# A change to a kernel

A Trainium2 kernel in raw Bass. Each change is traced through the code before it is run; then its result is given, and at the end why.

## The inputs

From the reference program:

~~~python
kernel_name = 'mk_gnn_ffn_d1_gnn_r8_b8a4d5'
~~~

The reference program's inputs, by name, type and shape:

~~~text
x: float32 [1250, 768]
src: int32 [41250]
dst: int32 [41250]
L0_gnn_W1: float32 [768, 768]
L0_gnn_att_src1: float32 [768]
L0_gnn_att_dst1: float32 [768]
L0_gnn_b1: float32 [768]
L0_gnn_W2: float32 [768, 768]
L0_gnn_att_src2: float32 [768]
L0_gnn_att_dst2: float32 [768]
L0_gnn_b2: float32 [768]
L0_ffn_Wqkv: float32 [768, 2304]
L0_ffn_Wproj: float32 [768, 768]
L0_ffn_Wrouter: float32 [768, 8]
L0_ffn_W1: float32 [8, 768, 384]
L0_ffn_W2: float32 [8, 384, 768]
L0_ffn_ln1_g: float32 [768]
L0_ffn_ln1_b: float32 [768]
L0_ffn_ln2_g: float32 [768]
L0_ffn_ln2_b: float32 [768]
~~~

## The kernel

This version passes the check below. Parts that the changes do not touch are left out, as marked.

~~~python
import numpy as np
import concourse.bass as bass
from concourse import mybir
from contextlib import ExitStack
N = 1250
P = 125
T = N // P
D = 768
KD = D // 128
HALF = D // 2
EDGES = 41250
H = 12
HD = D // H
NE = 8
# ... lines 15 to 25 left out
BANK = 512
S = 128
TILES = (2 * N + NE * (S - 1)) // S
# ... lines 29 to 67 left out
        self.eng, self.sem, self.base, self.turn, self.n = eng, sem, 0, 0, 0
# ... lines 69 to 74 left out
        self.base, self.n, self.turn, self.per = self.base + self.n, 0, i * per, per
    def end(self, turns):
        assert self.n == self.per, (self.n, self.per)
        self.base, self.n, self.turn = self.base + turns * self.per, 0, 0
def build(nc, x, src, dst, gw1, gas1, gad1, gb1, gw2, gas2, gad2, gb2,
# ... lines 80 to 91 left out
    def put(name, shape, dt, at=None):
# ... lines 93 to 100 left out
    ident = put("ident", [128, 128], f32)
# ... lines 102 to 104 left out
    stat = put("stat", [P, 2, 8], f32)
# ... lines 106 to 119 left out
    lg2 = put("lg2", [P, 2, N], f32)
# ... lines 121 to 127 left out
    hhi = put("hhi", [P, T, D], f32r)
    wall = put("wall", [128, KD, D], f32, at=HAT)
    HLO = top[0]
    hlo = put("hlo", [P, T, D], f32r)
# ... lines 132 to 135 left out
    WAT = top[0]
# ... lines 137 to 139 left out
    pthi = put("pthi", [P, 2, N], f32r, at=WAT)
    ptlo = put("ptlo", [P, 2, N], f32r, at=put.end)
# ... lines 142 to 266 left out
    xhi = put("xhi", [128, KD, S], f32r, at=put.end)
    xlo = put("xlo", [128, KD, S], f32r, at=put.end)
# ... lines 269 to 279 left out
    with ctx:
        ps = ctx.enter_context(nc.psum_tensor("ps", [128, 8 * BANK], f32))
        sems = {}
        def sem(name):
            if name not in sems:
                sems[name] = ctx.enter_context(nc.semaphore(name))
            return sems[name]
        def bank(b, rows=128, cols=BANK):
            return ps[0:rows, b * BANK:b * BANK + cols]
        def two(b, rows, cols):
            return ps[0:rows, b * BANK:(b + 2) * BANK].rearrange("p (a c) -> p a c", a=2)[:, :, 0:cols]
# ... lines 291 to 298 left out
        def halves(ap):
            return ap.rearrange("p (a c) -> p a c", a=2)
# ... lines 301 to 318 left out
        def split_act(act, n, stage, hi, chunks=range(KD)):
            for k in chunks:
                act.wait_ge(sem(f"w_in{k % 2}"), 16 * (KD // 2 * n + k // 2 + 1))
                act.activation(hi[:, k, :], stage[:, k % 2, :], ACT.Copy).then_inc(sem("w_hi"), 1)
# ... lines 323 to 327 left out
        def transposes2(pe, t):
            u = t % 2
            if t == 0:
                pe.wait_ge(sem("agg_lo"), T + 1)
# ... lines 332 to 338 left out
        def product2(pe, t):
# ... lines 340 to 343 left out
            else:
                pe.wait_ge(sem("tile_yfree"), T + t + 1)
            if t == 0:
                pe.wait_ge(sem("w_lo"), 2 * KD)
            for h in range(2):
                for k in range(KD):
                    last = three(pe, bank(4 + 2 * u + h, P, HALF), txhi2[:, u, k * P:(k + 1) * P], txlo2[:, u, k * P:(k + 1) * P],
                                 whi2[:, k, h * HALF:(h + 1) * HALF], wlo2[:, k, h * HALF:(h + 1) * HALF], k == 0, k == KD - 1)
# ... lines 352 to 357 left out
        def higher2(act, t):
            act.wait_ge(sem("tile_raw"), T + t + 3)
            act.wait_ge(sem("tile_y"), T + t + 1)
            act.activation(halves(txhi2[:, t % 2, :]), two(0, 128, 3 * P), ACT.Copy).then_inc(sem("tile_hi"), 1)
        def result2(act, t):
            act.wait_ge(sem("tile_y"), T + t + 3)
            act.wait_ge(sem("agg_sum"), T + 2)
            act.activation(halves(hhi[:, t, :]), two(4 + 2 * (t % 2), P, HALF), ACT.Copy).then_inc(sem("tile_yhi"), 1)
# ... lines 366 to 371 left out
        def lower2(dve, t):
            dve.wait_ge(sem("tile_hi"), T + t + 1)
            dve.tensor_tensor(halves(txlo2[:, t % 2, :]), two(0, 128, 3 * P), halves(txhi2[:, t % 2, :]).bitcast(f32),
                              ALU.subtract).then_inc(sem("tile_lo"), 1)
        def scores2(dve, t):
            y = two(4 + 2 * (t % 2), P, HALF)
# ... lines 378 to 380 left out
            dve.wait_ge(sem("tile_yfree"), T + t + 2)
            for a, col in ((0, es), (1, ed)):
                dve.wait_ge(sem("scored"), 2 * T + 2 * t + a)
                if t == T - 1 and a == 0:
                    dve.wait_ge(sem(f"g1_out{t % 2}"), 16 * (T // 2))
                dve.scalar_tensor_tensor(halves(tin[:, 1, :] if t == T - 1 else esb[:, 0:D]), y, 1.0, halves(att[:, a, :]),
                                         ALU.mult, ALU.mult, accum_out=col[:, t:t + 1]).then_inc(sem("scored"), 1)
                if t == T - 1 and a == 0:
# ... lines 389 to 395 stand in the diff
            dve.tensor_tensor(diag1[:, a * P:b * P].rearrange("p (t c) -> p t c", t=b - a),
                              ident[0:P, 0:P].rearrange("p (o c) -> p o c", o=1).broadcast_to([P, b - a, P]),
                              es[:, a:b].rearrange("p (t o) -> p t o", o=1).broadcast_to([P, b - a, P]), ALU.mult)\
                .then_inc(sem("agg_diag"), 1)
# ... lines 400 to 402 left out
        def broadcast2_pe(pe):
            pe.wait_ge(sem("agg_diag"), 3)
            for b, c in ((0, 500), (1, 500), (2, 125)):
                last = pe.matmul(bank(b, P, c), ones[:, 0:P], diag1[:, 500 * b:500 * b + c], start=True, stop=True)
            last.then_inc(sem("agg_esb_raw"), 1)
            pe.wait_ge(sem("agg_diag"), 4)
            pe.matmul(bank(3, P, 125), ones[:, 0:P], diag1[:, 1125:N], start=True, stop=True)\
                .then_inc(sem("agg_esb_raw"), 1)
        def broadcast2_act(act):
            act.wait_ge(sem("agg_esb_raw"), 3)
            act.activation(halves(esb[:, 0:1000]), two(0, P, 500), ACT.Copy).then_inc(sem("agg_esb"), 1)
            act.activation(esb[:, 1000:1125], bank(2, P, 125), ACT.Copy).then_inc(sem("agg_esb"), 1)
            act.wait_ge(sem("agg_esb_raw"), 4)
            act.activation(esb[:, 1125:N], bank(3, P, 125), ACT.Copy).then_inc(sem("agg_esb"), 1)
# ... lines 417 to 424 left out
        def v_turn(pe, t):
            if t < 2:
                pe.wait_ge(sem("agg_lo"), 2 * T + 1)
# ... lines 428 to 430 left out
            for k in range(KD):
                at = (t % 2 * 2 + k // 3) * BANK + k % 3 * P
                last = pe.transpose(ps[:, at:at + P], vtin[:, t % 3, k * 128:(k + 1) * 128], ident[0:P, 0:P])
            last.then_inc(sem("tile_raw"), 1)
        def v_half(pe, t, h):
# ... lines 436 to 438 left out
            if h == 0:
# ... lines 440 to 442 left out
                else:
                    pe.wait_ge(sem("tile_yfree"), 2 * T + t + 1)
# ... lines 445 to 449 left out
        def v_higher(act, t):
            act.wait_ge(sem("tile_raw"), 2 * T + t + 3)
            act.activation(xthi[:, :, t * P:(t + 1) * P].rearrange("p (a k) c -> p a k c", a=2),
                           two(t % 2 * 2, 128, 3 * P).rearrange("p a (k c) -> p a k c", k=3), ACT.Copy).then_inc(sem("tile_hi"), 1)
        def v_out(act, t):
            act.wait_ge(sem("tile_y"), 2 * T + t + 3)
            act.activation(val[:, :, t, :].rearrange("p (a r) c -> p a r c", a=2),
                           two(4 + 2 * (t % 2), P, HALF).rearrange("p a (r c) -> p a r c", c=128), ACT.Copy)\
                .then_inc(sem("tile_yfree"), 1)
        def v_lower(dve, t):
            dve.wait_ge(sem("tile_hi"), 2 * T + t + 1)
            dve.tensor_tensor(xtlo[:, :, t * P:(t + 1) * P].rearrange("p (a k) c -> p a k c", a=2),
                              two(t % 2 * 2, 128, 3 * P).rearrange("p a (k c) -> p a k c", k=3),
                              xthi[:, :, t * P:(t + 1) * P].rearrange("p (a k) c -> p a k c", a=2).bitcast(f32),
                              ALU.subtract).then_inc(sem("tile_lo"), 1)
# ... lines 465 to 476 left out
        def diagonal1(dve, a, b):
            dve.wait_ge(sem("scored"), 2 * b - 1)
            dve.tensor_tensor(diag0[:, a * P:b * P].rearrange("p (t c) -> p t c", t=b - a),
                              ident[0:P, 0:P].rearrange("p (o c) -> p o c", o=1).broadcast_to([P, b - a, P]),
                              es[:, a:b].rearrange("p (t o) -> p t o", o=1).broadcast_to([P, b - a, P]), ALU.mult)\
                .then_inc(sem("agg_diag"), 1)
        def broadcast1_pe(pe, pieces, n):
            pe.wait_ge(sem("agg_diag"), n)
            for b, at, c in pieces:
                last = pe.matmul(bank(b, P, c), ones[:, 0:P], diag0[:, at:at + c], start=True, stop=True)
            last.then_inc(sem("agg_esb_raw"), 1)
        def turned(pe, n, t, u):
            pe.wait_ge(sem("agg_w"), t + (T * n + 1))
            pe.wait_ge(sem("agg_lo"), t + (T * n + 1))
            for s in range(T):
# ... lines 492 to 502 stand in the diff
            if i == 2 * T - 1:
                last.then_inc(sem("agg_sum"), 1)
        def agg_pe(pe, n):
# ... lines 506 to 512 stand in the diff
            with pe.Fori(0, T // 2 - 1) as i:
                turned(pe, n, 2 * i + 2, 0)
                sums(2 * i + 1, 1)
                turned(pe, n, 2 * i + 3, 1)
# ... lines 517 to 519 left out
        def nine_act(act):
            act.wait_ge(sem("agg_esb_raw"), 1)
            act.activation(halves(esb[:, 0:1000]), two(4, P, 500), ACT.Copy).then_inc(sem("agg_esb"), 1)
            act.activation(esb[:, 1000:1125], bank(0, P, 125), ACT.Copy).then_inc(sem("agg_esb"), 1)
        def last_act(act):
            act.wait_ge(sem("agg_esb_raw"), 2)
            act.activation(esb[:, 1125:N], bank(1, P, 125), ACT.Copy).then_inc(sem("agg_esb"), 1)
        def sloped(act, n, t):
            act.wait_ge(sem("agg_raw"), t + (T * n + 1))
            act.activation(lg2[:, t % 2, :], esb[:, :], ACT.Identity, scale=SLOPE, bias=ed02[:, t:t + 1])\
                .then_inc(sem("agg_sl"), 1)
        def exponential(act, n, t):
            act.wait_ge(sem("agg_l"), t + (T * n + 1))
            act.activation(lg2[:, t % 2, :], lg2[:, t % 2, :], ACT.Exp, bias=zsum[:, t % 2, 0:1]).then_inc(sem("agg_e"), 1)
        def higher(act, n, t):
            act.wait_ge(sem("agg_raw"), t + (T * n + 3))
            act.wait_ge(sem("agg_sum"), t + (T * n + 1))
            act.activation(halves(pthi[:, t % 2, 0:1000]), two(0, P, 500), ACT.Copy).then_inc(sem("agg_hi"), 1)
            act.activation(pthi[:, t % 2, 1000:N], bank(2, P, 250), ACT.Copy).then_inc(sem("agg_hi"), 1)
        def distant(act, n, t):
# ... lines 540 to 543 left out
            act.activation(far[:, t % FARS, :], cnt[:, t, 0:N], ACT.Relu, scale=-FAR, bias=viol[0:P, 2:3]).then_inc(sem("far_ready"), 1)
        def agg_act(act, n, root, rows, after):
            act.wait_ge(sem("agg_esb"), 3 * n + 3)
            sloped(act, n, 0)
            sloped(act, n, 1)
            exponential(act, n, 0)
# ... lines 550 to 556 stand in the diff
                if 0 < k < T:
                    higher(act, n, k)
                if k + 2 < T:
                    sloped(act, n, k + 2)
# ... lines 561 to 564 left out
        def far_max(dve, order, n, t):
            dve.wait_ge(sem("far_ready"), T * n + t + 1)
            order.did(dve.tensor_tensor_reduce(cand[:, :], esb[:, :], far[:, t % FARS, :], 1.0, -FAR, ALU.subtract, ALU.max,
                                               zsum[:, t % 2, 2:3]))
        def shift_sum(dve, order, n, t):
            order.wait()
            order.did(dve.tensor_scalar(zsum[:, t % 2, 3:4], zsum[:, t % 2, 2:3], ed[:, t:t + 1], -1.0, ALU.add, ALU.mult))
        def shift(dve, order, n, t):
            order.wait()
            dve.scalar_tensor_tensor(zsum[:, t % 2, 0:1], zsum[:, t % 2, 3:4], SLOPE, zsum[:, t % 2, 3:4], ALU.mult, ALU.min)\
                .then_inc(sem("agg_m"), 1)
        def leaky(dve, n, t):
            dve.wait_ge(sem("agg_sl"), t + (T * n + 1))
            dve.scalar_tensor_tensor(lg2[:, t % 2, :], esb[:, :], ed[:, t:t + 1], lg2[:, t % 2, :], ALU.add, ALU.max)\
                .then_inc(sem("agg_l"), 1)
        def weigh(dve, n, t):
            dve.wait_ge(sem("agg_e"), t + (T * n + 1))
            dve.scalar_tensor_tensor(lg2[:, t % 2, :], lg2[:, t % 2, :], 1.0, cnt[:, t, 0:N], ALU.mult, ALU.mult,
                                     accum_out=wsum[:, t:t + 1]).then_inc(sem("agg_w"), 1)
        def lower(dve, n, t):
            dve.wait_ge(sem("agg_hi"), 2 * t + (2 * T * n + 2))
            dve.tensor_tensor(halves(ptlo[:, t % 2, 0:1000]), two(0, P, 500), halves(pthi[:, t % 2, 0:1000]).bitcast(f32), ALU.subtract)
            dve.tensor_tensor(ptlo[:, t % 2, 1000:N], bank(2, P, 250), pthi[:, t % 2, 1000:N].bitcast(f32), ALU.subtract)\
                .then_inc(sem("agg_lo"), 1)
        def ending(dve, order, n, t, finish):
            order.did(dve.reciprocal(zsum[:, t % 2, 5:6], wsum[:, t:t + 1]))
            dve.wait_ge(sem("agg_sum"), t + (T * n + 3))
            order.wait()
            finish(t, t % 2)
        def agg_dve(dve, order, n, before, finish, after):
            def maximum(t):
                far_max(dve, order, n, t)
# ... lines 597 to 604 stand in the diff
                    lower(dve, n, k)
                before(k)
                if 0 <= k - 2 < T:
                    ending(dve, order, n, k - 2, finish)
                if k + 2 < T:
                    leaky(dve, n, k + 2)
                after(k)
                if k + 3 < T:
# ... lines 613 to 621 stand in the diff
                step(k)
            dve.wait_ge(sem("agg_w"), T * (n + 1))
        PV0 = UNITS + RING
        PAIR = 2 * UNITS
# ... lines 626 to 644 left out
        def attention_pe(pe):
            pe.sem_inc(sem("pv"), PV0)
            def project(p, between=None, ahead=None):
                pe.wait_ge(sem("wq_lo"), p + 2)
                if not isinstance(p, int):
# ... lines 650 to 753 left out
            pe.wait_ge(sem("tile_yfree"), 3 * T + 2)
# ... lines 755 to 758 left out
        def attention_act(act):
            def split_qk(p):
# ... lines 761 to 763 left out
                act.activation(wqhi[:, :, :, :].rearrange("p m k c -> p (m k c)"),
                               wqst[:, :, :, :].rearrange("p m k c -> p (m k c)"), ACT.Copy).then_inc(sem("wq_hi"), 1)
            def set_raw(p, chunks=range(6)):
                if (not isinstance(p, int) or p > 0) and chunks[0] == 0:
                    act.wait_ge(sem("qk_split"), 2 * p)
                for j in chunks:
# ... lines 770 to 772 left out
                    act.activation(raw[:, m, at:at + n], bank(c, 128, n), ACT.Copy).then_inc(sem("raw_set"), 1)
            def set_k(p, e):
# ... lines 775 to 777 left out
                act.activation(kst[64 - r:128 - r, e, :], raw[r:r + 64, 1, :], ACT.Copy).then_inc(sem("kst_set"), 1)
            def set_q(p, e):
                r = 64 * e
                act.activation(q2[r:r + 64, e, :], qst[r:r + 64, e, :].bitcast(f32), ACT.Copy).then_inc(sem("q2_set"), 1)
            def set_m(p, e):
                r = 64 * (1 - e)
                act.wait_ge(sem("m_raw"), 2 * p + e + 1)
                act.activation(halves(q2[r:r + 1, e, 0:1000]), two(0, 1, 500), ACT.Copy).then_inc(sem("m_set"), 1)
                act.activation(q2[r:r + 1, e, 1000:N], bank(2, 1, 250), ACT.Copy).then_inc(sem("m_set"), 1)
            def numerators(p, e, g):
# ... lines 788 to 791 left out
                act.activation(outt[64 * e:64 * e + HD, ds(p, 1), g * GQ:(g + 1) * GQ].rearrange("c o q -> c (o q)"),
                               ps[0:HD, b:b + GQ], ACT.Copy).then_inc(sem("o_part"), 1)
# ... lines 794 to 857 left out
        def lower_qk(dve, p, m):
            dve.wait_ge(sem("wq_hi"), p + 1)
            last = dve.tensor_tensor(wqlo[:, m, :, :], wqst[:, m, :, :], wqhi[:, m, :, :].bitcast(f32), ALU.subtract)
            if m == 1:
                last.then_inc(sem("wq_lo"), 1)
        def attention_dve(dve, order):
# ... lines 864 to 866 left out
            def split(p, e, step):
# ... lines 868 to 876 left out
                elif step == 2:
                    dve.wait_ge(sem("q_hi"), 2 * p + e + 1)
                    dve.tensor_tensor(qst[64 - r:128 - r, e, :], raw[r:r + 64, 0, :], qst[r:r + 64, e, :].bitcast(f32),
                                      ALU.subtract).then_inc(sem("q_lo"), 1)
                else:
                    dve.wait_ge(sem("k_hi"), 2 * p + e + 1)
                    dve.tensor_tensor(k2[r:r + 64, e, :], raw[r:r + 64, 1, :], kst[r:r + 64, e, :].bitcast(f32),
                                      ALU.subtract).then_inc(sem("qk_split"), 1)
            def maximum(p, e, t):
                dve.wait_ge(sem("rough"), 20 * p + (10 * e + t + 1))
                dve.tensor_reduce(mcol[:, e, t:t + 1], ps[0:P, 0:N], AX.X, ALU.max, negate=True).then_inc(sem("max"), 1)
# ... lines 888 to 894 left out
            def outputs(p, e, g):
                b = pv_done(p, e, g)
                dve.tensor_copy(zt[64 * e:64 * e + HD, g * GQ:(g + 1) * GQ], ps[HD:2 * HD, b:b + GQ]).then_inc(sem("o_row"), 1)
            def last_outputs(p, g):
# ... lines 899 to 902 left out
                dve.tensor_tensor(heads(p, 1, g), ps[0:HD, b:b + GQ], z, ALU.mult).then_inc(sem("o_row"), 1)
# ... lines 904 to 923 left out
            def turn(p, both):
                head(p, 0, (p, 1), {LOWER_QK_AT[m]: lambda m=m: lower_qk(dve, p + 1, m) for m in range(2)},
                     lambda g: outputs(p, 0, g))
                for g in range(NG):
                    if g == 2:
                        outputs(p, 0, NG - 1)
                    inverse(p, g, both)
                    quotients(p, g, both)
                split(p + 1, 0, 0)
                split(p + 1, 0, 2)
                head(p, 1, (p + 1, 0), {SPLIT_AT: lambda: split(p + 1, 0, 1), SPLIT_AT + 1: lambda: split(p + 1, 0, 3)},
                     lambda g: outputs(p, 1, g))
                for step in (0, 2, 1, 3):
                    split(p + 1, 1, step)
                outputs(p, 1, NG - 1)
# ... lines 939 to 973 left out
        def o_pe(pe):
# ... lines 975 to 989 left out
            def turn(t):
                if t == T - 1:
                    pe.wait_ge(sem("n2_row"), T)
                else:
                    pe.wait_ge(sem("n2_row"), t + 1)
                if t >= 1:
                    pe.wait_ge(sem("rows_lo"), t)
                for k in range(KD):
                    if t == T - 1 and k == KD // 2:
                        last.then_inc(sem("tile_raw"), 1)
                        pe.wait_ge(sem("n2_row"), T + 1)
                    at = k // 3 * BANK + k % 3 * P
                    last = pe.transpose(ps[:, at:at + P], xnr[:, t % 2, k * 128:(k + 1) * 128], ident[0:P, 0:P])
                last.then_inc(sem("rows_raw"), 1)
            def route(t):
# ... lines 1005 to 1010 left out
                else:
                    pe.wait_ge(sem("rows_lo"), t + 1)
                for k in range(KD):
                    if t == T - 1 and k == KD // 2:
                        pe.wait_ge(sem("rows_lo"), t + 1)
# ... lines 1016 to 1018 left out
            for t in range(T):
# ... lines 1020 to 1022 left out
                if t >= 1:
                    turn(t - 1)
            route(T - 2)
            turn(T - 1)
            route(T - 1)
        def places_pe(pe):
# ... lines 1029 to 1033 left out
            for c in range(2 * T):
                pe.wait_ge(sem("onehot"), c + 1)
                last = pe.matmul(bank(2, S, TILES), ohr[:, c, :], ohc[:, c, :], start=c == 0, stop=c == 2 * T - 1)
            last.then_inc(sem("route_pe"), 1)
        def experts_pe(pe):
            def turn(j):
# ... lines 1040 to 1054 stand in the diff
            def turn_h(j):
                pe.wait_ge(sem("gelu"), j + 1)
                if j >= 1:
                    pe.wait_ge(sem("ht_lo"), j)
                for f in range(KF):
                    last = pe.transpose(ps[:, 3 * BANK + f * S:3 * BANK + (f + 1) * S], gel[:, f * 128:(f + 1) * 128], ident[:, :])
                last.then_inc(sem("ht_raw"), 1)
            def output(j):
# ... lines 1063 to 1065 left out
                if j >= 2:
                    pe.wait_ge(sem("y_row2"), j - 1)
                for h in range(2):
                    for f in range(KF):
                        last = three(pe, bank(4 + 2 * u + h, S, HALF), hthi[:, f, :], htlo[:, f, :],
                                     w2hi[:, u, f, h * HALF:(h + 1) * HALF], w2lo[:, u, f, h * HALF:(h + 1) * HALF],
                                     f == 0, f == KF - 1)
# ... lines 1073 to 1079 stand in the diff
                    hidden(i + 1)
                if i + 2 < TILES:
                    turn(i + 2)
                output(i)
                if i + 1 < TILES:
# ... lines 1085 to 1090 left out
        def _(sp):
# ... lines 1092 to 1223 left out
            for e in range(NE):
                if e >= 1:
                    sp.wait_ge(sem("w2_in"), 16 * e)
                if e == 2:
                    sp.wait_ge(sem("route_dve"), LAST_TILES)
# ... lines 1229 to 1237 stand in the diff
            pool.memset(eraw[:, :, :, :], -1).then_inc(sem("set_pool"), 1)
            order.did(pool.memset(ident[:, :], 0.0))
            order.did(pool.memset(edge[:, :, 0:LEAD], -1.0))
            order.did(pool.memset(lohi[:, 0, :], 0.0))
            order.did(pool.memset(lohi[:, 1, :], float(N)))
            order.did(pool.memset(lohi[:, 2, :], 0.0))
            order.wait()
            order.did(pool.affine_select(out=ident[:, :], in_=ident[:, :], compare_op=ALU.not_equal, fill=1.0,
# ... lines 1246 to 1256 left out
            order.did(pool.tensor_copy(identb[:, :], ident[0:P, 0:P]))
# ... lines 1258 to 1284 left out
            pool.wait_ge(sem("agg_sum"), 2 * T + 2)
# ... lines 1286 to 1296 left out
            pool.wait_ge(sem("tile_yfree"), 3 * T + 2)
# ... lines 1298 to 1332 left out
            def gather(j):
                if j >= 4:
                    pool.wait_ge(sem("rows_raw"), T + j - 3)
# ... lines 1336 to 1339 left out
            def add_first(j):
                pool.wait_ge(sem("y_row2"), j + 1)
                pool.indirect_dma_start(out=out[:, :], out_offset=bass.IndirectOffsetOnAxis(ap=index[:, 1, j:j + 1], axis=0),
                                        in_=results(j), in_offset=None, compute_op=ALU.add,
                                        bounds_check=N - 1, oob_is_err=False)\
                    .then_inc(sem(f"add_first{j % 3}"), 16)
            def add_second(j):
                if j >= 1:
                    pool.wait_ge(sem(f"add_first{(j - 1) % 3}"), 16 * ((j - 1) // 3 + 1))
                pool.indirect_dma_start(out=out[:, :], out_offset=bass.IndirectOffsetOnAxis(ap=index[:, 2, j:j + 1], axis=0),
                                        in_=results(j), in_offset=None, compute_op=ALU.add,
                                        bounds_check=N - 1, oob_is_err=False)\
                    .then_inc(sem(f"add_second{j % 3}"), 16)
# ... lines 1353 to 1355 left out
            order.did(pool.tensor_tensor(marked[:, 0, :], marked[:, 1, :], token[:, :], ALU.subtract))
# ... lines 1357 to 1364 left out
            gather(2)
            gather(3)
            pool.wait_ge(sem("route_dve"), ADDS)
            gather(4)
# ... lines 1369 to 1375 stand in the diff
            pe.wait_ge(sem("set_pool"), CONSTS)
            pe.wait_ge(sem("start_dve"), EDGES_F)
            for a in range(2):
                for c in range(3):
                    last = pe.transpose(ps[:, a * BANK + c * 128:a * BANK + (c + 1) * 128], efl[:, a, c, :], ident[:, :])
            last.then_inc(sem("start_pe"), 1)
            pe.wait_ge(sem("start_dve"), VIOL)
            pe.matmul(ps[0:1, 2 * BANK:2 * BANK + 1], viol[:, 0:1], viol[:, 1:2], start=True, stop=True).then_inc(sem("start_pe"), 1)
# ... lines 1384 to 1387 left out
            pe.sem_inc(sem("agg_raw"), 2)
            pe.sem_inc(sem("agg_sum"), 2)
            def transposes1(t):
                pe.wait_ge(sem("h1_row"), t + 1)
                pe.wait_ge(sem("tile_lo"), t + 2)
                for k in range(KD):
                    at = k // 3 * BANK + k % 3 * P
                    last = pe.transpose(ps[:, at:at + P], tin[:, t % 2, k * 128:(k + 1) * 128], ident[0:P, 0:P])
                last.then_inc(sem("tile_raw"), 1)
            def triple1(t, i):
                h, k, u = i // KD, i % KD, t % 2
                if i == 0:
                    pe.wait_ge(sem("tile_lo"), t + 3)
                    pe.wait_ge(sem("tile_yfree"), t + 1)
                if t == 0:
                    pe.wait_ge(sem("w_lo"), k + 1)
                last = three(pe, bank(4 + 2 * u + h, P, HALF), txhi[:, u, k * P:(k + 1) * P], txlo[:, u, k * P:(k + 1) * P],
                             whi[:, k, h * HALF:(h + 1) * HALF], wlo[:, k, h * HALF:(h + 1) * HALF], k == 0, k == KD - 1)
# ... lines 1406 to 1424 left out
            def tile_all(j):
                pe.wait_ge(sem("cnt_read"), j + 1)
                for h in range(3):
# ... lines 1428 to 1430 left out
                    def turn(r, first, last):
                        for u in range(8):
                            pe.wait_ge(sem("ohg_ready"), r * 8 + (ALL_STEPS * c + u + 1))
                            pe.matmul(bank(3, P, PACK), ohdg[:, u % 4, :], ohs[:, u % 4, 0:PACK],
                                      start=first and u == 0, stop=last and u == 7).then_inc(sem("ohg_free"), 1)
# ... lines 1436 to 1480 left out
        def _(act):
            def stats(t):
# ... lines 1483 to 1485 left out
                act.activation(lnj[:, :], row, ACT.Copy, accum_out=lnc[:, t, 0:1]).then_inc(sem("ln"), 1)
                act.wait_ge(sem("ln"), 4 * t + 1)
                act.activation(lnc[:, t, 1:2], lnc[:, t, 0:1], ACT.Copy, scale=-1.0 / D).then_inc(sem("ln"), 1)
# ... lines 1489 to 1498 left out
            def higher1(t):
                act.wait_ge(sem("tile_raw"), t + 3)
                act.wait_ge(sem("tile_y"), t + 1)
                act.activation(halves(txhi[:, t % 2, :]), two(0, 128, 3 * P), ACT.Copy).then_inc(sem("tile_hi"), 1)
            def result1(t):
                act.wait_ge(sem("tile_y"), t + 3)
                act.activation(halves(hhi[:, t, :]), two(4 + 2 * (t % 2), P, HALF), ACT.Copy).then_inc(sem("tile_yhi"), 1)
            def counted(j):
                act.wait_ge(sem("oh_free"), WINDOW * (j + 1))
                act.activation(packed[:, j % 2, :], bank(count_bank(j), P, PACK), ACT.Copy).then_inc(sem("cnt_read"), 1)
# ... lines 1509 to 1516 left out
            def weights2(k):
                act.wait_ge(sem(f"w_in{k % 2}"), 16 * (KD // 2 + k // 2 + 1))
                act.wait_ge(sem("oh_free"), STEPS)
                act.activation(whi2[:, k, :], wst[:, k % 2, :], ACT.Copy).then_inc(sem("w_hi"), 1)
# ... lines 1521 to 1535 left out
            for g in range(SCHEDULE):
# ... lines 1537 to 1543 left out
                if g < 2 * KD and g % 2 == 0:
                    act.wait_ge(sem(f"w_in{g // 6}"), 16 * (KD // 2))
                    act.activation(whi[:, g // 2, :], wall[:, g // 2, :], ACT.Copy).then_inc(sem("w_hi"), 1)
# ... lines 1547 to 1563 left out
                for t in range(T):
                    if g == turn_at(t - 2, 1):
                        if t == 0:
                            act.wait_ge(sem("agg_esb"), 3)
# ... lines 1568 to 1585 left out
            def root(k):
                if 0 <= k - 3 < T:
                    act.wait_ge(sem("var_a"), k - 2)
                    act.activation(stat[:, (k - 3) % 2, 2:4], stat[:, (k - 3) % 2, 2:4], ACT.Sqrt).then_inc(sem("root_a"), 1)
            def rows2(k):
                t = k - 3
                if 0 <= t < T:
                    act.wait_ge(sem("rstd_a"), t + 1)
                    for n, buf, c in (("xa", xab, 4), ("xn", xnb, 5)):
                        if t >= 1:
                            act.wait_ge(sem(f"{n}_out"), 32 * t)
                        act.activation(buf[:, :], xres[:, t % 2, :], ACT.Identity, scale=stat[:, t % 2, c:c + 1],
                                       bias=stat[:, t % 2, c + 2:c + 3]).then_inc(sem(f"{n}_row"), 1)
            def ahead(k):
# ... lines 1600 to 1602 left out
                if 0 <= k - 2 < KD:
                    act.activation(wvhi[:, k - 2, :], wvst[:, k - 2, :], ACT.Copy).then_inc(sem("w_hi"), 1)
# ... lines 1605 to 1613 left out
            def last_hi():
                act.wait_ge(sem("logit_raw"), T - 1)
                act.wait_ge(sem("tile_raw"), 3 * T + 3)
                act.activation(ythi[:, 0:3, :], bank(0, 128, 3 * P).rearrange("p (k c) -> p k c", k=3), ACT.Copy)\
                    .then_inc(sem("tile_hi"), 1)
                act.wait_ge(sem("rows_raw"), T)
                act.activation(ythi[:, 3:KD, :], bank(1, 128, 3 * P).rearrange("p (k c) -> p k c", k=3), ACT.Copy)\
                    .then_inc(sem("rows_hi"), 1)
            def y_hi(t):
                act.wait_ge(sem("rows_raw"), t + 1)
                if t >= 1:
                    act.wait_ge(sem("logit_raw"), t)
                act.activation(ythi[:, :, :].rearrange("p (a k) c -> p a (k c)", a=2), two(0, 128, 3 * P), ACT.Copy)\
                    .then_inc(sem("rows_hi"), 1)
            def root(t):
                act.wait_ge(sem("var_c"), t + 1)
                act.activation(stat[:, t % 2, 1:2], stat[:, t % 2, 1:2], ACT.Sqrt).then_inc(sem("root_c"), 1)
            act.wait_ge(sem("wr_in"), 16)
            act.activation(wrhl[:, :, 0:NE], wrst[:, :, :], ACT.Copy).then_inc(sem("route_act"), 1)
            for t in range(T):
                if t >= 1:
                    y_hi(t - 1)
                root(t)
                if t + 2 < T:
                    o_hi(act, t + 2)
# ... lines 1639 to 1644 stand in the diff
                e = act.value_load(etile[0:1, j:j + 1], min_val=0, max_val=NE - 1)
                act.activation(w1hi[:, j % 2, :, :].rearrange("p k c -> p (k c)"),
                               w1all[:, ds(e, 1), :, :].rearrange("p o k c -> p (o k c)"), ACT.Copy).then_inc(sem("w1_hi"), 1)
            def split_w2(j):
# ... lines 1649 to 1652 left out
                    act.wait_ge(sem("y_raw2"), j - 1)
                s = act.value_load(eslot[0:1, j:j + 1], min_val=0, max_val=1)
                act.wait_ge(sem("w2_in"), act.value_load(etile[0:1, j:j + 1], min_val=0, max_val=NE - 1) * 16 + 16)
                act.activation(w2hi[:, u, :, :].rearrange("p k c -> p (k c)"),
# ... lines 1657 to 1663 stand in the diff
                act.wait_ge(sem("h_raw"), j + 1)
                if j >= 1:
                    act.wait_ge(sem("ht_raw"), j)
                act.activation(gel[:, :], bank(2, S, FF), ACT.Gelu).then_inc(sem("gelu"), 1)
            def ht_hi(j):
# ... lines 1669 to 1671 left out
                act.activation(hthi[:, :, :].rearrange("p f c -> p (f c)"), bank(3, 128, KF * S), ACT.Copy).then_inc(sem("ht_hi"), 1)
            def row(j):
# ... lines 1674 to 1676 left out
                if j >= 3:
                    act.wait_ge(sem(f"add_first{j % 3}"), 16 * (j // 3))
                    act.wait_ge(sem(f"add_second{j % 3}"), 16 * (j // 3))
                act.activation(halves(results(j)), two(4 + 2 * u, S, HALF), ACT.Copy, scale=gslot[:, j:j + 1])\
                    .then_inc(sem("y_row2"), 1)
            act.wait_ge(sem("w1_in"), 16 * NE)
            act.wait_ge(sem("o_y"), T)
            act.wait_ge(sem("route_dve"), ETILE)
            split_w1(0)
# ... lines 1686 to 1693 stand in the diff
                    split_w1(i + 2)
                elif i + 1 < TILES:
                    split_w2(i + 1)
                if i >= 1:
                    row(i - 1)
                if i + 1 < TILES:
                    gelu(i + 1)
                if i + 2 < TILES:
                    x_hi(i + 2)
                    split_w2(i + 1)
                if i + 1 < TILES:
                    ht_hi(i + 1)
            row(TILES - 1)
        @block.vector
        def _(dve):
            order = Order(dve, sem("dve_order"))
            dve.sem_inc(sem("tile_lo"), 2)
            dve.sem_inc(sem("tile_yfree"), 2)
            dve.sem_inc(sem("agg_lo"), 1)
# ... lines 1713 to 1720 left out
            order.did(dve.tensor_copy(edge[:, :, LEAD:ECOLS], two(0, 128, 384)))
# ... lines 1722 to 1741 left out
            dve.tensor_scalar(flag[0:1, 0:1], ps[0:1, 2 * BANK:2 * BANK + 1], 0.0, None, ALU.is_gt).then_inc(sem("start_dve"), 1)
# ... lines 1743 to 1763 left out
            def weight1(k):
                dve.wait_ge(sem("w_hi"), k + 1)
                dve.tensor_tensor(wlo[:, k, :], wall[:, k, :], whi[:, k, :].bitcast(f32), ALU.subtract).then_inc(sem("w_lo"), 1)
            def lower1(t):
                dve.wait_ge(sem("tile_hi"), t + 1)
                dve.tensor_tensor(halves(txlo[:, t % 2, :]), two(0, 128, 3 * P), halves(txhi[:, t % 2, :]).bitcast(f32),
                                  ALU.subtract).then_inc(sem("tile_lo"), 1)
# ... lines 1771 to 1778 left out
            def rest1(t):
                dve.wait_ge(sem("tile_yhi"), t + 1)
                dve.tensor_tensor(halves(hlo[:, t, :]), two(4 + 2 * (t % 2), P, HALF), halves(hhi[:, t, :]).bitcast(f32), ALU.subtract)\
                    .then_inc(sem("tile_yfree"), 1)
# ... lines 1783 to 1785 left out
            def finish1(t, u):
# ... lines 1787 to 1790 left out
                dve.scalar_tensor_tensor(halves(tin[:, u, :]), two(4 + 2 * u, P, HALF), zsum[:, u, 5:6],
                                         halves(brow[:, :]), ALU.mult, ALU.add).then_inc(sem("agg_read"), 1)
            def weights2(k):
                dve.wait_ge(sem("w_hi"), KD + k + 1)
                dve.tensor_tensor(wlo2[:, k, :], wst[:, k % 2, :], whi2[:, k, :].bitcast(f32), ALU.subtract).then_inc(sem("w_lo"), 1)
# ... lines 1796 to 1806 left out
            def tile_all(j):
                for h in range(3):
                    c = 3 * j + h
                    nodes = iota[:, 0:3 * PACK].rearrange("p (c three) -> p c three", three=3)[:, :, h]
                    def turn(r, first):
                        for u in range(8):
                            dve.wait_ge(sem("ohg_free"), r * 8 + (ALL_STEPS * c + u + 5))
                            if first and u == 0:
                                s_col = d_col = selfc[:, j:j + 1]
                            else:
                                q = r * 8 + (u - 1)
                                s_col, d_col = edge[:, 0, ds(q, 1)], edge[:, 1, ds(q, 1)]
                            dve.tensor_scalar(ohdg[:, u % 4, :], iota[:, j * P:(j + 1) * P], d_col, None, ALU.is_equal)
                            dve.tensor_scalar(ohs[:, u % 4, 0:PACK], nodes, s_col, None, ALU.is_equal).then_inc(sem("ohg_ready"), 1)
# ... lines 1821 to 1827 left out
            def first_layer(near):
                for g in range(SCHEDULE):
# ... lines 1830 to 1859 left out
                    for t in range(T):
                        if g == turn_at(t - 2, 2):
                            leaky(dve, 0, t)
                        if g == turn_at(t - 3, 5):
                            if t == 0:
                                dve.wait_ge(sem("agg_esb"), 3)
# ... lines 1866 to 1887 left out
            with dve.Else():
                order.n = at_branch
                dve.memset(ps[0:P, 2 * BANK:4 * BANK], 0.0).then_inc(sem("cleared"), 1)
# ... lines 1891 to 1895 left out
            dve.wait_ge(sem("agg_esb"), 6)
# ... lines 1897 to 1935 left out
            def after2(k):
                if 0 <= k - 3 < KD:
                    dve.wait_ge(sem("w_hi"), KD * 2 + k - 2)
                    dve.tensor_tensor(wvlo[:, k - 3, :], wvst[:, k - 3, :], wvhi[:, k - 3, :].bitcast(f32),
                                      ALU.subtract).then_inc(sem("w_lo"), 1)
# ... lines 1941 to 1966 left out
            def y_lo(t):
                dve.wait_ge(sem("rows_hi"), t + 1)
                dve.tensor_tensor(ytlo[:, :, :].rearrange("p (a k) c -> p a (k c)", a=2), two(0, 128, 3 * P),
                                  ythi[:, :, :].rearrange("p (a k) c -> p a (k c)", a=2).bitcast(f32), ALU.subtract)\
                    .then_inc(sem("rows_lo"), 1)
            def last_lo():
                dve.wait_ge(sem("tile_hi"), 3 * T + 1)
                dve.tensor_tensor(ytlo[:, 0:3, :], bank(0, 128, 3 * P).rearrange("p (k c) -> p k c", k=3),
                                  ythi[:, 0:3, :].bitcast(f32), ALU.subtract).then_inc(sem("tile_lo"), 1)
                dve.wait_ge(sem("rows_hi"), T)
                dve.tensor_tensor(ytlo[:, 3:KD, :], bank(1, 128, 3 * P).rearrange("p (k c) -> p k c", k=3),
                                  ythi[:, 3:KD, :].bitcast(f32), ALU.subtract).then_inc(sem("rows_lo"), 1)
# ... lines 1979 to 1988 left out
            def normed(t):
# ... lines 1990 to 1992 left out
                if t >= 2:
                    dve.wait_ge(sem(f"xg_out{u}"), 32 * (t // 2))
                    dve.wait_ge(sem("rows_raw"), t - 1)
# ... lines 1996 to 2002 left out
            dve.tensor_tensor(wrhl[:, :, NE:2 * NE], wrst[:, :, :], wrhl[:, :, 0:NE].bitcast(f32), ALU.subtract).then_inc(sem("route_dve"), 1)
# ... lines 2004 to 2041 left out
            tiles, cum, first, limit = (ecol[:, c, :] for c in range(4))
# ... lines 2043 to 2085 left out
            order.did(dve.scalar_tensor_tensor(limit, first, float(S), amount.rearrange("p e o -> p (e o)"), ALU.mult, ALU.add))
            mark = bank(2, S, TILES)
# ... lines 2088 to 2094 left out
            order.did(dve.tensor_tensor(owner[:, 0, :, :], reach[:, :, 0:NE], reach[:, :, 1:NE + 1], ALU.subtract))
# ... lines 2096 to 2108 left out
            def split_w1(j):
                e = dve.value_load(etile[0:1, j:j + 1], min_val=0, max_val=NE - 1)
                dve.wait_ge(sem("w1_hi"), j + 1)
                dve.tensor_tensor(w1lo[:, j % 2, :, :].rearrange("p k c -> p (k c)"),
                                  w1all[:, ds(e, 1), :, :].rearrange("p o k c -> p (o k c)"),
                                  w1hi[:, j % 2, :, :].rearrange("p k c -> p (k c)").bitcast(f32), ALU.subtract).then_inc(sem("w1_lo"), 1)
            def split_w2(j):
                u = j % 2
                if j == 0:
                    dve.wait_ge(sem("route_dve"), W2_SLOT)
                s = dve.value_load(eslot[0:1, j:j + 1], min_val=0, max_val=1)
                dve.wait_ge(sem("w2_hi"), j + 1)
                dve.tensor_tensor(w2lo[:, u, :, :].rearrange("p k c -> p (k c)"),
# ... lines 2122 to 2127 stand in the diff
                    .then_inc(sem("rows_lo"), 1)
            def ht_lo(j):
                dve.wait_ge(sem("ht_hi"), j + 1)
                dve.tensor_tensor(htlo[:, :, :].rearrange("p f c -> p (f c)"), bank(3, 128, KF * S),
                                  hthi[:, :, :].rearrange("p f c -> p (f c)").bitcast(f32), ALU.subtract).then_inc(sem("ht_lo"), 1)
# ... lines 2133 to 2139 left out
            def w2_tables():
                dve.sem_inc(sem("w2_lo"), 1)
                dve.wait_ge(sem("route_dve"), ADDS)
                dve.tensor_scalar(upto[:, :], cum, 1.0, None, ALU.add).then_inc(sem("route_dve"), 1)
                order.did(dve.scalar_tensor_tensor(owner[:, 2, :, :], over_i(ecol[:, 6, :]), -1.0, owner[:, 0, :, :], ALU.add, ALU.mult))
                order.wait()
# ... lines 2146 to 2155 stand in the diff
            split_w2(0)
            ht_lo(0)
            for i in range(TILES):
                if i + 2 < TILES:
# ... lines 2160 to 2162 left out
                if i + 1 < TILES:
# ... lines 2164 to 2168 left out
def kernel(**inputs):
# ... lines 2170 to 2177 left out
    o = nc.dram_tensor("out_0_dram", (N, D), mybir.dt.float32, kind="ExternalOutput").ap()
# ... lines 2179 to 2181 left out
~~~

## The check

Each version is built for the chip and then run in the instruction-level simulator with its race detector on. The run must end, and the outputs must be finite and agree with the reference within bounds. A version can fail by a data race, a semaphore race, a deadlock, NaN or inf, wrong values, a read of memory that it has not written, or a refusal by the build. The simulator fills memory that was never written with NaN and refuses most reads of bytes that still belong to an earlier tile. The race detector takes semaphore waits and drains, with what follows from them, as order. Queue order serves between TensorE's matmuls and transposes, except in the row-tile case below; on another engine it does not order a compute instruction's write after an earlier compute instruction's read, whatever the distance. It also counts as data races, when nothing orders them, two engines on one PSUM bank and 32-partition quadrant, reads included; two matmuls from different row tiles of one tiling mode into one bank and quadrant; and two Pool instructions in which different Q7 cores both read or both write the same 16 partitions, the cores being counted from each operand's start partition. A wait on an engine's compute instruction covers its earlier compute instructions. Most reads of SBUF or PSUM bytes last written under another tensor's name are refused, padding included.

## Change 1, to the kernel above

~~~diff
--- before.py
+++ after.py
@@ -389,7 +389,10 @@
                     diagonal2(dve, T - 1, T)
             if t == T - 1:
                 slopes2(dve, T - 1, T)
-            dve.tensor_tensor(halves(hlo[:, t, :]), y, halves(hhi[:, t, :]).bitcast(f32), ALU.subtract)\
+            else:
+                low2(dve, t)
+        def low2(dve, t):
+            dve.tensor_tensor(halves(hlo[:, t, :]), two(4 + 2 * (t % 2), P, HALF), halves(hhi[:, t, :]).bitcast(f32), ALU.subtract)\
                 .then_inc(sem("tile_yfree"), 1)
         def diagonal2(dve, a, b):
             dve.wait_ge(sem("scored"), 2 * T + 2 * b - 1)
@@ -492,11 +495,45 @@
                 at = (s // 4) * BANK + s % 4 * P
                 last = pe.transpose(ps[0:P, at:at + P], lg2[:, u, s * P:(s + 1) * P], ident[0:P, 0:P])
             last.then_inc(sem("agg_raw"), 1)
+        def turned_first(pe):
+            pe.wait_ge(sem("agg_w"), T + 1)
+            pe.wait_ge(sem("agg_lo"), T + 1)
+            for s in range(T):
+                at = (s // 4) * BANK + s % 4 * P
+                last = pe.transpose(ps[0:P, at:at + P], lg2[:, 0, s * P:(s + 1) * P], ident[0:P, 0:P])
+                if s in (3, 7):
+                    last.then_inc(sem("agg_esb_raw"), 1)
+            last.then_inc(sem("agg_raw"), 1)
+        def higher_first(act):
+            act.wait_ge(sem("agg_sum"), T + 1)
+            for b in range(2):
+                act.wait_ge(sem("agg_esb_raw"), b + 5)
+                act.activation(pthi[:, 0, 500 * b:500 * b + 500], bank(b, P, 500), ACT.Copy).then_inc(sem("agg_esb"), 1)
+            act.wait_ge(sem("agg_raw"), T + 3)
+            act.activation(pthi[:, 0, 1000:N], bank(2, P, 250), ACT.Copy).then_inc(sem("agg_hi"), 2)
+        def lower_first(dve):
+            for b in range(2):
+                dve.wait_ge(sem("agg_esb"), b + 7)
+                dve.tensor_tensor(ptlo[:, 0, 500 * b:500 * b + 500], bank(b, P, 500),
+                                  pthi[:, 0, 500 * b:500 * b + 500].bitcast(f32), ALU.subtract).then_inc(sem("agg_diag"), 1)
+            dve.wait_ge(sem("agg_hi"), 2 * T + 2)
+            dve.tensor_tensor(ptlo[:, 0, 1000:N], bank(2, P, 250), pthi[:, 0, 1000:N].bitcast(f32), ALU.subtract)\
+                .then_inc(sem("agg_lo"), 1)
         def triple_sum(pe, n, t, u, i):
             h, s = i // T, i % T
+            first = n == 1 and isinstance(t, int) and t == 0
             if i == 0:
-                pe.wait_ge(sem("agg_lo"), t + (T * n + 2))
+                if first:
+                    pe.wait_ge(sem("agg_diag"), 5)
+                else:
+                    pe.wait_ge(sem("agg_lo"), t + (T * n + 2))
                 pe.wait_ge(sem("agg_read"), t + (T * n + 1))
+            if first and i == 4:
+                pe.wait_ge(sem("agg_diag"), 6)
+            if first and i == 8:
+                pe.wait_ge(sem("agg_lo"), T + 2)
+            if first and i == T - 1:
+                pe.wait_ge(sem("tile_yfree"), 2 * T + 2)
             last = three(pe, bank(4 + 2 * u + h, P, HALF), pthi[:, u, s * P:(s + 1) * P],
                          ptlo[:, u, s * P:(s + 1) * P], hhi[:, s, h * HALF:(h + 1) * HALF],
                          hlo[:, s, h * HALF:(h + 1) * HALF], s == 0, s == T - 1)
@@ -506,7 +543,7 @@
             def sums(t, u, steps=range(2 * T)):
                 for i in steps:
                     triple_sum(pe, n, t, u, i)
-            turned(pe, n, 0, 0)
+            turned_first(pe)
             sums(0, 0, range(T))
             turned(pe, n, 1, 1)
             sums(0, 0, range(T, 2 * T))
@@ -550,7 +587,7 @@
             distant(act, n, 3)
             for k in range(T + 3):
                 if k == 0:
-                    higher(act, n, 0)
+                    higher_first(act)
                 if k + 1 < T:
                     exponential(act, n, k + 1)
                 root(k)
@@ -597,8 +634,6 @@
                 shift_sum(dve, order, n, t)
                 shift(dve, order, n, t)
             def step(k):
-                if k == 0:
-                    lower(dve, n, 0)
                 if k + 1 < T:
                     weigh(dve, n, k + 1)
                 if 0 < k < T:
@@ -613,9 +648,13 @@
                     maximum(k + 3)
             maximum(0)
             leaky(dve, n, 0)
-            maximum(1)
+            far_max(dve, order, n, 1)
             weigh(dve, n, 0)
+            shift_sum(dve, order, n, 1)
+            shift(dve, order, n, 1)
             leaky(dve, n, 1)
+            lower_first(dve)
+            low2(dve, T - 1)
             maximum(2)
             dve.wait_ge(sem("agg_w"), T * n + 1)
             for k in range(T + 3):
@@ -1040,15 +1079,24 @@
                 pe.wait_ge(sem(f"g_in{j % 4}"), 16 * (j // 4 + 1))
                 pe.wait_ge(sem("rows_lo"), T + j)
                 for k in range(KD):
+                    if j == 0 and k == KD // 2:
+                        last.then_inc(sem("agg_raw"), 1)
                     at = k // 3 * BANK + k % 3 * S
                     last = pe.transpose(ps[:, at:at + S], rows(j)[:, k * 128:(k + 1) * 128], ident[:, :])
                 last.then_inc(sem("rows_raw"), 1)
             def hidden(j):
-                pe.wait_ge(sem("rows_lo"), T + j + 1)
+                if j == 0:
+                    pe.wait_ge(sem("agg_lo"), 2 * T + 2)
+                else:
+                    pe.wait_ge(sem("rows_lo"), T + j + 1)
                 pe.wait_ge(sem("w1_lo"), j + 1)
                 if j >= 1:
                     pe.wait_ge(sem("gelu"), j)
                 for k in range(KD):
+                    if j == 0 and k == KD // 2:
+                        pe.wait_ge(sem("rows_lo"), T + 1)
+                    if j == 0 and k == KD - 2:
+                        turn(1)
                     last = three(pe, bank(2, S, FF), xhi[:, k, :], xlo[:, k, :], w1hi[:, j % 2, k, :], w1lo[:, j % 2, k, :],
                                  k == 0, k == KD - 1)
                 last.then_inc(sem("h_raw"), 1)
@@ -1073,7 +1121,6 @@
                 last.then_inc(sem("y_raw2"), 1)
             turn(0)
             hidden(0)
-            turn(1)
             turn_h(0)
             for i in range(TILES):
                 if i + 1 < TILES:
@@ -1229,9 +1276,9 @@
                 if e >= 2:
                     sp.wait_ge(sem("w2_lo"), sp.value_load(upto[0:1, e - 2:e - 1], min_val=1, max_val=TILES + 1))
                 sp.dma_start(w2st[:, e % 2, :, :], w2.rearrange("e (k r) f -> e r k f", r=128)[e, :, :, :]).then_inc(sem("w2_in"), 16)
-            for name in ("add_first", "add_second"):
-                for r in range(3):
-                    sp.wait_ge(sem(f"{name}{r}"), 16 * ((TILES + 2 - r) // 3))
+            for r in range(3):
+                sp.wait_ge(sem(f"add_first{r}"), 16 * ((TILES + 1 - r) // 3))
+                sp.wait_ge(sem(f"add_second{r}"), 16 * ((TILES + 2 - r) // 3))
         @block.gpsimd
         def _(pool):
             order = Order(pool, sem("pool_order"))
@@ -1369,7 +1416,8 @@
             for j in range(TILES):
                 if j + 5 < TILES:
                     gather(j + 5)
-                add_first(j)
+                if j + 1 < TILES:
+                    add_first(j)
                 add_second(j)
         @block.tensor
         def _(pe):
@@ -1639,6 +1687,7 @@
             last_hi()
             act.wait_ge(sem("route_dve"), GAP)
             act.activation(gcol[:, :, 1:2], gcol[:, :, 0:1], ACT.Exp).then_inc(sem("route_act"), 1)
+            act.activation(stat[0:1, 0, 1:2], stat[0:1, 0, 1:2], ACT.Gelu)
             def split_w1(j):
                 if j >= 2:
                     act.wait_ge(sem("h_raw"), j - 1)
@@ -1657,7 +1706,17 @@
                                w2st[:, ds(s, 1), :, :].rearrange("p o k c -> p (o k c)"), ACT.Copy)\
                     .then_inc(sem("w2_hi"), 1)
             def x_hi(j):
+                if j == 0:
+                    act.wait_ge(sem("agg_raw"), 2 * T + 3)
+                    act.activation(xhi[:, 0:3, :].rearrange("p k c -> p (k c)"), bank(0, 128, 3 * S), ACT.Copy)\
+                        .then_inc(sem("agg_hi"), 1)
+                    act.wait_ge(sem("rows_raw"), T + 1)
+                    act.activation(xhi[:, 3:6, :].rearrange("p k c -> p (k c)"), bank(1, 128, 3 * S), ACT.Copy)\
+                        .then_inc(sem("rows_hi"), 1)
+                    return
                 act.wait_ge(sem("rows_raw"), T + j + 1)
+                if j == 1:
+                    act.wait_ge(sem("h_raw"), 1)
                 act.activation(xhi[:, :, :].rearrange("p (a k) c -> p a (k c)", a=2), two(0, 128, 3 * S), ACT.Copy)\
                     .then_inc(sem("rows_hi"), 1)
             def gelu(j):
@@ -1686,8 +1745,8 @@
             x_hi(0)
             split_w1(1)
             split_w2(0)
+            x_hi(1)
             gelu(0)
-            x_hi(1)
             ht_hi(0)
             for i in range(TILES):
                 if i + 2 < TILES:
@@ -2122,6 +2181,16 @@
                                   w2st[:, ds(s, 1), :, :].rearrange("p o k c -> p (o k c)"),
                                   w2hi[:, u, :, :].rearrange("p k c -> p (k c)").bitcast(f32), ALU.subtract).then_inc(sem("w2_lo"), 1)
             def x_lo(j):
+                if j == 0:
+                    dve.wait_ge(sem("agg_hi"), 4 * T + 1)
+                    dve.tensor_tensor(xlo[:, 0:3, :].rearrange("p k c -> p (k c)"), bank(0, 128, 3 * S),
+                                      xhi[:, 0:3, :].rearrange("p k c -> p (k c)").bitcast(f32), ALU.subtract)\
+                        .then_inc(sem("agg_lo"), 1)
+                    dve.wait_ge(sem("rows_hi"), T + 1)
+                    dve.tensor_tensor(xlo[:, 3:6, :].rearrange("p k c -> p (k c)"), bank(1, 128, 3 * S),
+                                      xhi[:, 3:6, :].rearrange("p k c -> p (k c)").bitcast(f32), ALU.subtract)\
+                        .then_inc(sem("rows_lo"), 1)
+                    return
                 dve.wait_ge(sem("rows_hi"), T + j + 1)
                 dve.tensor_tensor(xlo[:, :, :].rearrange("p (a k) c -> p a (k c)", a=2), two(0, 128, 3 * S),
                                   xhi[:, :, :].rearrange("p (a k) c -> p a (k c)", a=2).bitcast(f32), ALU.subtract)\
@@ -2146,10 +2215,10 @@
                 order.did(dve.tensor_reduce(pick[:, 0, :], owner[:, 2, :, :], AX.X, ALU.add))
                 order.wait()
                 dve.tensor_scalar(eslot[:, :], pick[:, 0, :], 1.0, None, ALU.add).then_inc(sem("route_dve"), 1)
+            w2_tables()
             split_w1(0)
             x_lo(0)
             weight(0)
-            w2_tables()
             split_w1(1)
             x_lo(1)
             weight(1)
~~~

### Trace

1. The hunks in order.
   - scores2: for t = T-1 the hlo subtraction moves into `low2` (banks 6 and 7, `tile_yfree`).
   - New `turned_first`, `higher_first` and `lower_first` work on banks 0 to 2, pthi, ptlo and lg2, with `agg_esb_raw`, `agg_esb`, `agg_diag`, `agg_hi` and `agg_lo`. `triple_sum` gets waits for the first tile.
   - agg_pe, agg_act and agg_dve call them, and `maximum(1)` is opened around `weigh(0)`.
   - Experts on PE: turn(0) signals `agg_raw` halfway, and turn(1) moves inside hidden(0).
   - SP: new final counts.
   - Pool: no `add_first(TILES-1)`.
   - ACT: a Gelu on stat, a split x_hi(0), and x_hi(1) before gelu(0).
   - DVE: a split x_lo(0), and `w2_tables` first.

2. Do the reused counters land right, with T = 10?
   - `agg_esb_raw` stands at 4 after broadcast2_pe, so s = 3 and s = 7 give 5 and 6, matching `b + 5`.
   - `agg_esb` stands at 6, and ACT gives 7 and 8, matching `b + 7`.
   - `agg_diag` stands at 4, then 5 and 6.
   - `agg_raw` is 2+T before, T+3 after the first tile, 2T+2 at the layer's end, then 2T+3 in turn(0).
   - `agg_hi` goes from 2T to 2T+2 by one increment of 2, ends at 4T, then 4T+1.
   - `agg_lo` goes T+1, T+2, 2T+1, 2T+2.
   All match. The Trainium skill's overview says compute semaphores step by 1. The increment of 2 on an activation is a small open risk of a refusal.

3. Do the banks collide in the first tile? With P = 125, s = 0..3 fill bank 0 with 500 columns, s = 4..7 bank 1, and s = 8, 9 bank 2. ACT reads bank b only after PE has left it. DVE reads bank b after ACT's increment for that bank. turned(1) rewrites bank 0 after `agg_lo` T+2, which DVE raises last. That closes the reuse. pthi lies over `diag1`, and `agg_esb_raw` 5 covers PE's earlier products, which read it.

4. Is hlo[:, 9] ready? s = 9 is i = T-1, which waits `tile_yfree` 2T+2, raised by low2(9). Banks 6 and 7 are first written by sums(1, 1), later on PE, so the same wait covers them. Banks 4 and 5 held tile 8, whose low2 precedes lower_first on DVE, so `agg_diag` 5 covers that read.

5. Can this deadlock? DVE's weigh(0) needs exponential(0), which needs leaky(0). Both precede distant(3) and higher_first on ACT. shift(1) then runs after `agg_e`, and leaky(1) precedes lower_first. PE's turned_first needs only `agg_w` T+1 and `agg_lo` T+1. higher_first needs PE alone, so no cycle appears. cand and zsum slot 2 are ordered by `order.wait()` in shift_sum(1).

6. Experts: hidden(0) starts on `agg_lo` 2T+2 with chunks 0 to 2. At k = 3 it waits `rows_lo` T+1. At k = 4 turn(1) writes banks 0 and 1, whose readers are covered by that value, while the sum stays open in bank 2. x_hi(1) would overwrite xhi while k = 4 and 5 still read it, since `rows_raw` T+2 now comes before them. The added `act.wait_ge(sem("h_raw"), 1)` closes that, and x_lo(1) inherits it through `rows_hi` T+2. h_raw 1 does not depend on gelu(0), so placing x_hi(1) first is harmless.

7. The Gelu on stat[0:1, 0, 1:2] reads a column that root(8) wrote. DVE's uses for tile 8 precede the rows that PE turned for T-1, which last_hi awaited by `rows_raw` T. The operand is ordered and in SBUF. `w2_tables` moved ahead waits `route_dve` ADDS. The line that raises it is not printed, nor is weight(j).

8. Pool's tail, with TILES = (2500 + 1016) // 128 = 27. Does dropping add_first(26) lose rows? add_second(j) waits only for add_first(j-1), so "first" must mean the lower tile. Tile 26 is filled only when all eight experts have rows, and then it belongs to expert 7, where no row is a token's first. The arithmetic survives. SP's counts fit: firsts 9, 9, 8 from (28, 27, 26) // 3, and seconds 9, 9, 9.

9. Which waits went with the removed call? add_first begins with `pool.wait_ge(sem("y_row2"), j + 1)`. add_second has no such wait: its only one is `add_first{(j - 1) % 3}`.
   - Trip j = 0: add_first(0) waits `y_row2` 1, and add_second(0) follows it on Pool.
   - Middle trip j = 13: add_first waits 14, and add_second(13) is covered.
   - Last trip j = 26: j + 5 < 27 is false and j + 1 < 27 is false, so only add_second(26) is issued. It waits add_first1 at 16 * (25 // 3 + 1) = 144, the completion of add_first(25), which itself waited only `y_row2` 26.
   The DMA reads results(26), which ACT's row(26) writes before raising `y_row2` to 27. Nothing on Pool waits for 27.

10. Does another line order them? row(26) waits add_first2 and add_second2 at 128, both from tile 23. These order earlier reads of the slot before the write, not the write before this read. SP's final waits come after the DMA. row(26) also needs output(26) on PE, and no Pool line shown in this loop waits for that. The source read and ACT's write are therefore unordered. The DMA can take the slot's old rows or meet the write. Out-of-range indices in tile 26 might leave no rows to move, yet the source operand is still all of results(26).

11. Weighing: the new first-tile pipeline, the split x rows and the counts hold. The fault met is the lost `y_row2` 27 wait before add_second(26), an unordered ACT write and DMA read of the same SBUF bytes. The forecast is a data race. What could spare it is a detector that skips sources of rows outside the bounds. A refusal of the increment of 2 is less likely.

Verdict before the run: it fails with a data race (chance of passing: 10 in 100).

### Result

The version failed with a data race.

~~~text
RaceCondition: Single-core race (core 0)
READ(yrow2_199) without proper synchronization with prior op WRITE(yrow2_199) which is Activation instruction #1623, but this READ is only synchronized with Activation instructions through #1622. The current op is SDMA packets on SWDGE queue 0 (qPoolDynamic) engines 0,1,2,3,4,5,6,7,8,9,10,11,12,13,14,15 (#89 on engine 0).
Prior Instruction I-16384 : ACT Activation wait:S[add_second2]>=128 out=[dt.float32@yrow2_199_set:[[768, 128], [1, 768]]] in=[dt.float32@ps_set+2048:[[4096, 128], [512, 2], [1, 384]], 0, dt.float32@gslot_182_set+26:[[27, 128], [1, 1]], 0] func=ActivationFunctionType.Copy  update:S[y_row2]++1
Current Instruction I-1446 :  PL DMACopy out=[dt.float32@out_0_dram_set:[[768, 1250], [1, 768]]] in=[dt.float32@yrow2_199_set:[[768, 128], [1, 768]], dt.int32@index_176_set+80:[[81, 128], [1, 1]], R[Pool_val_1249_1444]] queue=qPoolDynamic mode=Copy oob_is_err=False cce_op=AluOpType.add single_packet=False ant_dge_precooked=False  update:S[add_second2]+=16
~~~

## Trying a fix

Step 9 of the trace found this fault. ACT #1623 is row(26), which raises `y_row2` to 27; Pool's knowledge ends at #1622. The read of yrow2_199 is add_second(26). The repair must supply Pool's wait for `y_row2` 27 on the trip that skips `add_first`.

~~~diff
--- before.py
+++ after.py
@@ -1419,4 +1419,6 @@
                 if j + 1 < TILES:
                     add_first(j)
+                else:
+                    pool.wait_ge(sem("y_row2"), j + 1)
                 add_second(j)
         @block.tensor
~~~

On trip 26 Pool now waits for `y_row2` 27, which row(26) raises on completion, so add_second(26) reads results(26) after the write. row(26) waits only for additions of tile 23 and for PE, and for `gslot` 27 from DVE, so no cycle appears. No count changes and no space is taken. The remaining risk is a second fault that the race hid, such as wrong values from the dropped addition or a race in the first-tile pipeline; most of that ran before this point. Chance of passing: 86 in 100.

The patched version passed the check.

The pass confirms that the wait for 27 was missing and that the race hid no second fault that the check finds on this input; the patched version was not run on a chip. It cures the fault and adds no order beyond what the kernel had before the change. Nothing of the change is given up, and the printed lines show no other place to mend. The forecast's "waits only for additions of tile 23 and for PE" rests partly on left-out lines 1674 to 1676 of `row`.

## Why change 1 failed

The deciding rule is in the check and the code: a read of bytes that another engine wrote needs a wait that covers its writer. Before the change `add_first(j)` made that wait on each trip, and `add_second(j)` followed it on Pool.

The DMA page of the Trainium skill says that DMA engines do not wait on semaphores and that the issuing sequencer must. A chip could thus add old or half-written rows into `out` whenever tile 26 holds tokens (not run).

The trace in hindsight. Step 9 decided it by listing the wait lost with the removed call, and step 10 found no other order; the message confirms both. Step 3 (what `pthi` lies over) and step 7 (DVE's uses of `stat`, the line that raises ADDS) rested on left-out lines. The patched version keeps those places, the split first tile, the changed SP counts and the increment of 2 on `agg_hi`, and passes, so for the build and simulator these doubts are settled. Step 10's doubt, whether sources of out-of-range rows are skipped, did not spare it: the message reports the read and names the whole [128, 768] source. Step 8's claim that no first row can fall in tile 26 also needs what the left-out lines put in `index`: the tiles in the order of the experts, and each token's lower tile as its first. The pass is consistent with that and does not prove it for other inputs.

To carry over. When a call is removed or skipped on some trip of a loop, list the waits inside it and check that each call still issued is ordered after its producer of that trip, by a wait of its own or by another that covers it.
